# A change to a kernel

A Trainium2 kernel in raw Bass. Each change is traced through the code before it is run; then its result is given, and at the end why.

## The inputs

From the reference program:

~~~python
kernel_name = 'mk_macaron_d4_jaxref_r8_9ecdd6'
~~~

The reference program's inputs, by name, type and shape:

~~~text
L0_attn_x: float32 [4, 512, 128]
L0_attn_wq: float32 [128, 128]
L0_attn_bq: float32 [128]
L0_attn_wu: float32 [128, 128]
L0_attn_bu: float32 [128]
L0_ffn_router_w: float32 [128, 8]
L0_ffn_w0_kernel: float32 [8, 128, 688]
L0_ffn_w1_kernel: float32 [8, 128, 688]
L0_ffn_wo_kernel: float32 [8, 688, 128]
L1_attn_attention_mask: int32 [4, 512]
L1_attn_Wk: float32 [128, 128]
L1_attn_bk: float32 [128]
L1_attn_Wka: float32 [128, 128]
L1_attn_bka: float32 [128]
L1_attn_Wv: float32 [128, 128]
L1_attn_bv: float32 [128]
L1_attn_gamma: float32 [128]
L1_attn_beta: float32 [128]
L1_ffn_w1_w: float32 [512, 128]
L1_ffn_w1_s: float32 [512]
L1_ffn_w2_w: float32 [512, 128]
L1_ffn_w2_s: float32 [512]
L1_ffn_h1_w: float32 [512, 512]
L1_ffn_h1_s: float32 [512]
L1_ffn_h2_w: float32 [512, 512]
L1_ffn_h2_s: float32 [512]
L1_ffn_w3_w: float32 [128, 512]
L1_ffn_w3_s: float32 [128]
L2_attn_Wq: float32 [128, 128]
L2_attn_bq: float32 [128]
L2_attn_Wk: float32 [128, 128]
L2_attn_bk: float32 [128]
L2_attn_Wv: float32 [128, 128]
L2_attn_bv: float32 [128]
L2_attn_Wo: float32 [128, 128]
L2_attn_bo: float32 [128]
L2_ffn_Wr: float32 [128, 8]
L2_ffn_br: float32 [8]
L2_ffn_W_up: float32 [4, 128, 341]
L2_ffn_b_up: float32 [4, 341]
L2_ffn_W_down: float32 [8, 341, 128]
L2_ffn_b_down: float32 [8, 128]
L3_attn_w_q: float32 [128, 128]
L3_attn_w_k: float32 [128, 128]
L3_attn_w_v: float32 [128, 128]
L3_attn_w_o: float32 [128, 128]
L3_ffn_Wr: float32 [128, 8]
L3_ffn_br: float32 [8]
L3_ffn_W1: float32 [8, 128, 512]
L3_ffn_b1: float32 [8, 512]
L3_ffn_W2: float32 [8, 512, 256]
L3_ffn_b2: float32 [8, 256]
L3_ffn_W3: float32 [8, 256, 128]
L3_ffn_b3: float32 [8, 128]
~~~

## The kernel

This version passes the check below. Parts that the changes do not touch are left out, as marked.

~~~python
from contextlib import ExitStack
import numpy as np
import concourse.bass as bass
from concourse import mybir
ALU = mybir.AluOpType
ACT = mybir.ActivationFunctionType
F32 = mybir.dt.float32
BF16 = mybir.dt.bfloat16
F32R = mybir.dt.float32r
I32 = mybir.dt.int32
U32 = mybir.dt.uint32
X = mybir.AxisListType.X
EPS = 1e-5
NT = 16
CHUNKS = 4
# ... lines 16 to 20 left out
class Signal:
    def __init__(self, sem):
        self.sem, self.n, self.value, self.counted = sem, 0, {}, False
    def tick(self, *key):
        self.n += 1
        self.value[key] = self.n
        return self.sem, 1
# ... lines 28 to 31 left out
    def at(self, *key):
        return self.sem, self.value[key] if self.counted else 1
    def now(self):
        return self.sem, self.n
class Queue:
    def __init__(self, e, counting=False):
        self.e, self.passed, self.counting = e, {}, counting
    def wait_ge(self, sem, value):
        if value and self.passed.get(sem.name, 0) < value:
            self.passed[sem.name] = value
            self.e.wait_ge(sem, value)
class Counting:
    def __getattr__(self, name):
        return lambda *a, **k: self
class Stage:
    def __init__(self, pe, act, dve, pool, sp, banks=None, free=None):
# ... lines 48 to 59 stand in the diff
    e.matmul(o, l[0], r[0], start=start, stop=False)
    e.matmul(o, l[0], r[1], start=False, stop=False)
    return e.matmul(o, l[1], r[0], start=False, stop=stop)
def build(nc, ins, out):
    ctx = ExitStack()
    with ctx:
        signals = []
        def signal(name):
            signals.append(Signal(ctx.enter_context(nc.semaphore(name))))
            return signals[-1]
        sb = lambda n, s, d=F32: ctx.enter_context(nc.sbuf_tensor(n, s, d))
        wide = [ctx.enter_context(nc.psum_tensor(f"bank{i}", [128, 1024], F32))[:, :] for i in range(4)]
        bank = [wide[i // 2][:, i % 2 * 512:i % 2 * 512 + 512] for i in range(8)]
# ... lines 73 to 80 left out
        st = sb("st", [128, NT, 6])
# ... lines 82 to 85 left out
        def take(name, n, dt=F32):
            size = -(-n * (2 if dt == BF16 else 4) // 64) * 64
            a = nc.sbuf_base
            for lo, hi in sorted(mem["used"]):
                if a < hi and a + size > lo:
                    a = hi
            assert a + size <= nc.sbuf_top, (name, n, a + size, nc.sbuf_top)
            mem["n"] += 1
            mem["used"].append((a, a + size))
            return nc.alloc_sbuf_tensor_at(f"{name}{mem['n']}", [128, n], dt, offset=a)[:, :]
# ... lines 96 to 103 left out
        def cF(name):
            a, b = CF_AT[name]
            return cf[:, a:b]
# ... lines 107 to 109 left out
        ident, iota = cF("ident"), cF("iota")
        identb, tri, onesb = cB("ident"), cB("tri"), cB("ones")
# ... lines 112 to 117 left out
        pre_in = [signal("pre_in0"), signal("pre_in1")]
        step, steppool = signal("dve_step"), signal("pool_step")
        stage_end = signal("stage_end")
        xsum, var, rstd, xn_vector, xn_scalar = (signal(n) for n in ("xsum", "var", "rstd", "xn_vector", "xn_scalar"))
        feat, xt_set, route_mm, logits = (signal(n) for n in ("feat", "xt_set", "route_mm", "logits"))
        exp_set = signal("exp_set")
        w_hi, w_set, w_lo, x_hi, x_set, x_lo = (signal(n) for n in ("w_hi", "w_set", "w_lo", "x_hi", "x_set", "x_lo"))
        mask_set, rank, slot_set, one_hot, dispatched = (signal(n) for n in ("mask_set", "rank", "slot_set", "one_hot", "dispatched"))
        up_done, gelu_set, down_done, y_done = (signal(n) for n in ("up_done", "gelu_set", "down_done", "y_done"))
        def transpose(e, o, i):
            p = i.shape[0]
            return e.transpose(o, i, ident[0:p, 0:p] if i.dtype == F32 else identb[0:p, 0:p])
        def tile_key(m, t):
            return (m, t // 4) if t % 4 == 3 else (m, t // 4, t % 4)
        def scalar_norm(m):
# ... lines 133 to 142 stand in the diff
                a = e.bn_aggr(mv[:, t, :], st[:, t, :])
            a.then_inc(*var.tick(m, c))
        def stats_pool(q, m, c):
            e, k = q.e, slice(4 * c, 4 * c + 4)
            def chain(a):
                a.then_inc(*steppool.tick())
                q.wait_ge(*steppool.now())
            def root(r, v):
                chain(e.tensor_scalar(r, v, EPS, None, ALU.add))
                return e.tensor_tensor(r, r, cF("mhalf")[:, k], ALU.pow)
            q.wait_ge(*const_in.at())
            q.wait_ge(*var.at(m, c))
            if m == 4:
                chain(root(rs[:, k], mv[:, k, 1]))
                chain(e.tensor_tensor(sq[:, k], mv[:, k, 1], rs[:, k], ALU.mult))
                chain(e.tensor_tensor(sq[:, k], sq[:, k], rs[:, k], ALU.mult))
                chain(root(sq[:, k], sq[:, k]))
                e.tensor_tensor(rs[:, k], rs[:, k], sq[:, k], ALU.mult).then_inc(*rstd.tick(m, c))
            elif scalar_norm(m):
                e.tensor_scalar(nb[:, k], mv[:, k, 0], -1.0, None, ALU.mult)
                chain(root(rs[:, k], mv[:, k, 1]))
                e.tensor_tensor(nb[:, k], nb[:, k], rs[:, k], ALU.mult).then_inc(*rstd.tick(m, c))
            else:
                root(rs[:, k], mv[:, k, 1]).then_inc(*rstd.tick(m, c))
        def norm_dve(q, m, c):
            if not scalar_norm(m):
                q.wait_ge(*rstd.at(m, c))
                for t in range(4 * c, 4 * c + 4):
                    a = q.e.tensor_scalar(XN[m % 2][:, t, 0:128], x[:, t, :], mv[:, t, 0:1], rs[:, t:t + 1], ALU.subtract, ALU.mult)
                a.then_inc(*xn_vector.tick(m, c))
        def norm_act(q, m, c):
            if scalar_norm(m):
                q.wait_ge(*rstd.at(m, c))
                for t in range(4 * c, 4 * c + 4):
                    a = q.e.activation(XN[m % 2][:, t, 0:128], x[:, t, :], ACT.Identity, bias=nb[:, t:t + 1], scale=rs[:, t:t + 1])
# ... lines 178 to 186 left out
        def features_act(q, m, c, stage):
            q.wait_ge(*feat.at(m, c))
            q.e.copy(XT[m % 2][:, c * 512:(c + 1) * 512], bank[stage.banks[c]]).then_inc(*xt_set.tick(m, c))
        def finish_pe(q, m, c, stage, pre):
            if m < LAST:
                if c == 3:
                    pre.pe(q)
                if m != 4 and c >= 2:
                    features_pe(q, m, c - 2, stage)
        def finish_act(q, m, c, stage, pre):
            if m < LAST:
                if c > 0:
                    norm_act(q, m, c - 1)
                if c == 3 and m != 4:
                    pre.act(q)
# ... lines 202 to 215 stand in the diff
                if c == 3:
                    pre.pool(q)
                if c >= 2:
                    pre.halve_pool(q, c - 2)
        def finish_sp(q, m, c):
            if m == LAST:
                q.wait_ge(*xsum.at(m, c))
                q.e.dma_start(o_dram[:, 4 * c:4 * c + 4, :], x[:, 4 * c:4 * c + 4, :]).then_inc(*out_done.land())
        def begin_pe(q, m, stage, pre):
# ... lines 225 to 227 left out
            if pre.route is not None:
                stage.free(q, "logits")
                q.wait_ge(*pre_in[m % 2].at(m if pre.loaded is None else pre.loaded))
            for c in range(CHUNKS):
                if c >= 2:
                    features_pe(q, m, c, stage)
                if pre.route is not None:
                    q.wait_ge(*xt_set.at(m, c))
                    for t in range(4 * c, 4 * c + 4):
                        a = e.matmul(bank[stage.banks["logits"]][:, t * 8:t * 8 + 8], XT[m % 2][:, t * 128:(t + 1) * 128],
                                     pre.route, start=True, stop=True)
            if pre.route is not None:
                a.then_inc(*route_mm.tick(m))
        def begin_act(q, m, stage, pre):
            norm_act(q, m, 3)
            if m == 4:
                pre.act(q)
                return
            for c in (2, 3):
                features_act(q, m, c, stage)
            pre.halve_act(q, 2)
            if pre.route is not None:
# ... lines 250 to 257 stand in the diff
        def barrier(q, m, between=None):
            q.e.drain().then_inc(*stage_end.tick(m))
            if between is not None:
                between(q)
            q.wait_ge(stage_end.sem, 5 * (m + 1))
        def router_dve(q, n, lg, raw, tmp, mx):
            e = q.e
# ... lines 265 to 270 left out
            e.reciprocal(mx, mx).then_inc(*step.tick())
            q.wait_ge(*step.now())
            e.tensor_tensor(raw, tmp, bc8(mx), ALU.mult).then_inc(*step.tick())
            q.wait_ge(*step.now())
        def router_act(q, n, tmp):
            q.wait_ge(*step.at("shifted", n))
            q.e.activation(tmp, tmp, ACT.Exp, bias=0.0, scale=1.0).then_inc(*exp_set.tick(n))
        def argmax_dve(q, v, m, mx, tmp, vm):
# ... lines 279 to 283 left out
            e.tensor_tensor(tmp, tmp, te3(cF("ridx")), ALU.mult).then_inc(*step.tick())
# ... lines 285 to 295 left out
        def pre_l0(m):
# ... lines 297 to 302 left out
            def halve_act(q, c):
                q.wait_ge(*xn_set(m).at(m, c))
                q.e.copy(part(hi, c), part(xn, c)).then_inc(*x_hi.tick(m, c))
            def halve_pool(q, c):
                q.wait_ge(*x_hi.at(m, c))
                q.e.tensor_tensor(part(lo, c), part(xn, c), part(hi, c).bitcast(F32), ALU.subtract).then_inc(*x_lo.tick(m, c))
            return Pre(sp, (hi, lo), route=rw, halve_act=halve_act, halve_pool=halve_pool)
        def l0_ffn(n, pre, prepare):
            m = n + 1
            RING = 10
            xs = pre.buf
            first = len(mem["used"])
            w_in = [[twin("w", size) for size in (FH + 64, 640)] for _ in range(3)]
            wh = [[take("wh", size, F32R) for size in (FH + 64, 640)] for _ in range(2)]
            w_out = [twin("wo", 768) for _ in range(2)]
            woh = [take("woh", 768, F32R) for _ in range(2)]
            qr = [take("q", 512) for _ in range(4)]
# ... lines 320 to 327 left out
            d = [take("d", 512, F32R) for _ in range(8)]
            d += [z[:, i * 512:(i + 1) * 512] for z in (XTr[n % 2], XNr[n % 2]) for i in range(4)]
            both = take("xd", 8 * 1024, F32R)
            eoT = [take("eoT", 1024) for _ in range(2)]
# ... lines 332 to 349 left out
            def pe(q):
# ... lines 351 to 466 left out
                for c in range(CHUNKS):
                    if c >= 2:
                        q.wait_ge(*xsum.at(m, c - 2))
                        combine(c, 0, 4).then_inc(*y_done.tick(n, c))
                    finish_pe(q, m, c, stage, nxt)
            def act(q):
                e = q.e
                q.wait_ge(*step.at("shifted", n))
                e.activation(ex, diff, ACT.Exp, bias=0.0, scale=1.0).then_inc(*exp_set.tick(n))
                def split_in(i, k):
# ... lines 477 to 479 left out
                    e.copy(wh[i % 2][k], w_in[i % 3][k][0]).then_inc(*w_hi.tick(n, i, k))
                def split_out(i):
# ... lines 482 to 485 left out
                    e.copy(woh[i % 2][0:48, 640:], w_out[i % 2][0][0:48, 640:]).then_inc(*w_hi.tick(n, i, "out"))
# ... lines 487 to 506 left out
                def place(use):
                    if use[0] == "turn":
                        t = use[1]
                        q.wait_ge(*turned.at(n, t))
                        e.copy(d[t], bank[7]).then_inc(*ct_set.tick(n, t))
                    elif use[0] == "gates":
                        for h in range(2):
                            q.wait_ge(*rank.at(n, "gates", h))
                            e.copy(eoq[h], bank[6 + h]).then_inc(*ct_set.tick(n, "gates", h))
                    elif use[0] == "eo":
                        k, r = use[1:]
                        q.wait_ge(*gates_set.at(n, k, r))
                        e.copy(eo[:, k, 4 * r:4 * r + 4, 0, :], eoq[r].rearrange("p (g n) -> p g n", g=4)).then_inc(*eo_hi.tick(n, k, r))
# ... lines 520 to 541 left out
            def dve(q):
# ... lines 543 to 582 left out
                e.scalar_tensor_tensor(G[:, :, 0:8], ex, 0.5, bc8(mx), ALU.mult, ALU.mult).then_inc(*gates_set.tick(n, "tokens"))
                def product(i, f):
# ... lines 585 to 587 left out
                    e.tensor_tensor(v, v, up_bank(i, f)[1] if f < 5 else up_bank(i, f)[0][64:112, :], ALU.mult).then_inc(*mul_set.tick(n, i, f))
# ... lines 589 to 599 left out
                def weigh(k, r, p):
# ... lines 601 to 605 left out
                    e.tensor_tensor(eoq[r].rearrange("p (g n) -> p g n", g=4), p.rearrange("p (g n) -> p g n", g=4),
                                    gs[:, 4 * r:4 * r + 4, k:k + 1].to_broadcast([128, 4, 128]), ALU.mult).then_inc(*gates_set.tick(n, k, r))
# ... lines 608 to 640 left out
                for c in range(CHUNKS):
                    y = wide[c % 2].rearrange("p (t z n) -> p t z n", t=4, z=2)
                    xc = x[:, 4 * c:4 * c + 4, :]
                    q.wait_ge(*y_done.at(n, c))
                    chain(e.tensor_tensor(xc, xc, y[:, :, 0, :], ALU.add))
                    e.tensor_tensor(xc, xc, y[:, :, 1, :], ALU.add).then_inc(*xsum.tick(m, c))
# ... lines 647 to 724 left out
        def pre_l1(m):
# ... lines 726 to 744 left out
            def act(q):
                q.wait_ge(*pre_in[m % 2].at(m))
                for s in raw:
                    q.e.copy(W[s][0], raw[s]).then_inc(*w_hi.tick(m, s))
# ... lines 749 to 756 left out
        def l1_ffn(n, pre, prepare):
# ... lines 758 to 780 left out
            def pe(q):
                e = q.e
                def claim(use):
# ... lines 784 to 818 left out
            def act(q):
                e = q.e
                def halve_x(c):
                    if c >= 2:
                        q.wait_ge(*l1_b.at(n, c - 2, 3))
                    e.copy(xx[c % 2][0], xT[:, c * 512:(c + 1) * 512]).then_inc(*x_hi.tick(n, c))
                def claim(s, c, f):
# ... lines 826 to 834 left out
                def up(c):
                    for f in range(4):
                        t = claim("up", c, f)
                        q.wait_ge(*up_done.at(n, c, f))
                        e.activation(t, bank[place["a", c, f]], ACT.Silu, bias=0.0, scale=sc[:, 0, f:f + 1]).then_inc(*gelu_set.tick(n, "a", c, f))
                        h = refill("up", c)
                        q.wait_ge(*l1_q.at(n, "b", c, f))
                        e.copy(h[:, f * 512:(f + 1) * 512], t).then_inc(*l1_h_hi.tick(n, c, f))
                    if c + 1 < CHUNKS:
                        halve_x(c + 1)
                def h1(c):
                    for f in range(4):
                        t = claim("h1", c, f)
                        q.wait_ge(*l1_mid.at(n, "h1", c, f))
                        e.activation(t, bank[place["h1", c, f]], ACT.Gelu, bias=0.0, scale=sc[:, 2, f:f + 1]).then_inc(*gelu_set.tick(n, "h1", c, f))
                        g = refill("h1", c)
                        q.wait_ge(*gelu_set.now())
                        e.copy(g[:, f * 512:(f + 1) * 512], t).then_inc(*l1_g_hi.tick(n, c, f))
                def h2(c):
                    for f in range(4):
# ... lines 855 to 857 left out
                        e.activation(last[c % 2][:, f, :], bank[place["h2", c, f]], ACT.Gelu, bias=0.0,
# ... lines 859 to 869 left out
            def dve(q):
# ... lines 871 to 874 left out
                def lower(i, f, t, done):
                    s = slice(f * 512, (f + 1) * 512)
                    e.tensor_tensor(hr[i][1][:, s], t, hr[i][0][:, s].bitcast(F32), ALU.subtract).then_inc(*done)
                def up(c):
                    for f in range(4):
# ... lines 880 to 882 left out
                        e.scalar_tensor_tensor(t, bank[place["b", c, f]], sc[:, 1, f:f + 1], t, ALU.mult, ALU.mult).then_inc(*l1_q.tick(n, "b", c, f))
# ... lines 884 to 892 left out
                def down(c):
                    for j in range(4):
# ... lines 895 to 897 left out
                        e.scalar_tensor_tensor(y, bank[place["down", c, j]][:, 0:128], 0.5, s3, ALU.mult, ALU.mult).then_inc(*step.tick(n, "down", c, j))
                        q.wait_ge(*step.now())
                        e.tensor_tensor(x[:, t, :], x[:, t, :], y, ALU.add).then_inc(*xsum.tick(*tile_key(m, t)))
                    finish_dve(q, m, c, nxt)
# ... lines 902 to 914 left out
            def pool(q):
                q.wait_ge(*x_set.at(n, 2))
                for k in range(4):
                    nxt.early(q, k)
                for c in range(CHUNKS):
                    finish_pool(q, m, c, nxt)
            def sp(q):
                nxt.sp(q)
                for c in range(CHUNKS):
                    finish_sp(q, m, c)
                nxt.late(q)
            def free(q, what):
                if what == "logits":
                    q.wait_ge(*xsum.at(m, 3))
                elif what >= 2:
                    q.wait_ge(*xt_set.at(m, what - 2))
# ... lines 931 to 940 stand in the diff
            for c in range(CHUNKS):
                uses += [("x", c), ("k", c), ("v", c), ("w", c)]
                uses += [("o", c - 2)] if c > 1 else []
            uses += [("o", 2), ("o", 3)]
            place, before = turns(uses, 5)
            def sp(q):
                for o, s in ((wk, "WkT1"), (wka, "WkaT1"), (wv, "WvT1")):
                    q.e.dma_start(o, ins[s]).then_inc(*pre_in[m % 2].land(m))
                for i, s in enumerate(("gamma", "beta", "bk", "bka", "bv")):
                    q.e.dma_start(cols[:, i:i + 1], ins["L1_attn_" + s].rearrange("(p a) -> p a", a=1)).then_inc(*pre_in[m % 2].land(m))
# ... lines 951 to 958 stand in the diff
                q.wait_ge(*xn_set(m).at(m, c))
                for j in range(4):
                    a = transpose(q.e, p[:, j * 128:(j + 1) * 128], xn[:, 4 * c + j, :])
                a.then_inc(*w4_turn.tick(c))
            def turn_act(q, c):
                q.wait_ge(*pre_in[m % 2].at(m))
                q.wait_ge(*w4_turn.at(c))
                q.e.activation(xT[:, c * 512:(c + 1) * 512], bank[place["x", c]], ACT.Identity, bias=cols[:, 1:2],
                               scale=cols[:, 0:1]).then_inc(*w4_xt.tick("x", c))
            def project_pe(q, c):
                s = slice(c * 512, (c + 1) * 512)
                q.wait_ge(*pre_in[m % 2].at(m))
                p = claim(q, ("k", c))
                q.wait_ge(*w4_xt.at("x", c))
                q.e.matmul(p, wk, xT[:, s], start=True, stop=True).then_inc(*key_mm.tick("k", c))
                p = claim(q, ("v", c))
                q.e.matmul(p, wv, xT[:, s], start=True, stop=True).then_inc(*key_mm.tick("v", c))
                p = claim(q, ("w", c))
                q.wait_ge(*key_set.at("k", c))
                q.e.matmul(p, wka, keys[c % 2], start=True, stop=True).then_inc(*key_mm.tick("w", c))
            def project_act(q, c):
                s = slice(c * 512, (c + 1) * 512)
                q.wait_ge(*pre_in[m % 2].at(m))
                if c >= 2:
                    q.wait_ge(*kk_set.at(c - 2))
                q.wait_ge(*key_mm.at("k", c))
                q.e.activation(keys[c % 2], bank[place["k", c]], ACT.Identity, bias=cols[:, 2:3], scale=1.0).then_inc(*key_set.tick("k", c))
                q.wait_ge(*key_mm.at("v", c))
                q.e.activation(vals[:, s], bank[place["v", c]], ACT.Identity, bias=cols[:, 4:5], scale=1.0).then_inc(*key_set.tick("v", c))
                q.wait_ge(*step.at("bias"))
                q.wait_ge(*key_mm.at("w", c))
                q.e.activation(kw[:, s], bank[place["w", c]], ACT.Exp, bias=cols[:, 3:4], scale=128 ** -0.5).then_inc(*key_set.tick("w", c))
            def project_pool(q, c):
                s = slice(c * 512, (c + 1) * 512)
                q.wait_ge(*key_set.at("w", c))
                q.e.tensor_tensor(kk[:, s], kw[:, s], keys[c % 2], ALU.mult).then_inc(*kk_set.tick(c))
            def pe(q):
                q.wait_ge(*xsum.at(m, 3))
# ... lines 997 to 1015 stand in the diff
                def add(c):
# ... lines 1017 to 1024 stand in the diff
                        turn_pe(q, c + 1)
                        project_pe(q, c + 1)
                    if c > 0:
# ... lines 1028 to 1060 stand in the diff
                        add(c - 1)
                add(CHUNKS - 1)
            def pool(q):
                for c in range(CHUNKS):
                    if c + 1 < CHUNKS:
                        project_pool(q, c + 1)
                    if c > 0:
                        finish_pool(q, m, c - 1, nxt)
                finish_pool(q, m, CHUNKS - 1, nxt)
            def sp(q):
# ... lines 1071 to 1073 left out
                nxt.late(q)
# ... lines 1075 to 1084 left out
        def pre_l2(m):
            hi, lo = XNr[1 - m % 2], XTr[1 - m % 2]
            cut = lambda z, c: z[:, c * 512:(c + 1) * 512]
            def halve_act(q, c):
                q.wait_ge(*xt_set.at(m, c))
                q.e.copy(cut(hi, c), cut(XT[m % 2], c)).then_inc(*x_hi.tick(m, c))
            def halve_pool(q, c):
                q.wait_ge(*x_hi.at(m, c))
                q.e.tensor_tensor(cut(lo, c), cut(XT[m % 2], c), cut(hi, c).bitcast(F32), ALU.subtract).then_inc(*x_lo.tick(m, c))
            if m == L2_SECOND:
                return Pre(lambda q: None, l2_kept["buf"] + ((hi, lo),), route=l2_kept["wr"], halve_act=halve_act, halve_pool=halve_pool,
                           loaded=L2_FIRST)
# ... lines 1097 to 1113 left out
            def early(q, k):
                e = q.e
                q.wait_ge(*pre_in[m % 2].at(m))
                if k == 0:
                    e.tensor_copy(wuh, wu).then_inc(*w_lo.tick(m, "up high"))
                    q.wait_ge(*w_lo.now())
                    for g in range(4):
                        o = slice(g * FM, (g + 1) * FM)
                        a = e.tensor_tensor(wul[:, o], wu[:, o], wuh[:, o].bitcast(F32), ALU.subtract)
                    a.then_inc(*w_lo.tick(m, "up"))
                else:
                    r, o = slice(0, 128 if k < 3 else 86), slice((k - 1) * 1024, k * 1024)
                    e.tensor_copy(wdh[r, o], wd[r, o]).then_inc(*w_lo.tick(m, "down high", k))
                    q.wait_ge(*w_lo.now())
                    for h in range(2):
                        o = slice((k - 1) * 1024 + h * 512, (k - 1) * 1024 + h * 512 + 512)
# ... lines 1130 to 1132 left out
            l2_kept["buf"] = (wrb, bu, (wuh, wul), (wdh, wdl))
            return Pre(sp, l2_kept["buf"] + ((hi, lo),), route=wr, early=early, halve_act=halve_act, halve_pool=halve_pool, loaded=m)
        def l2_ffn(n, pre, prepare):
# ... lines 1136 to 1164 left out
            def pe(q):
# ... lines 1166 to 1180 left out
                def up(i, f):
# ... lines 1182 to 1188 left out
                    mm3(e, bank[k % 3][0:fn, :], part(whu, slice(None), slice(o, o + fn)),
                        part(xs, slice(None), cut)).then_inc(*up_done.tick(n, i, f))
# ... lines 1191 to 1217 left out
            def act(q):
                e = q.e
                router_act(q, n, tmp)
                def up(i, f):
# ... lines 1222 to 1226 left out
                    e.activation(z, bank[up_at[i, f] % 3][0:fn, :], ACT.Silu, bias=bu[0:fn, i % 4, f:f + 1]).then_inc(*gelu_set.tick(n, i, f))
                    if i >= 3:
                        q.wait_ge(*down_done.at(n, i - 3, 3))
                    q.wait_ge(*w_lo.at(n, "ones"))
                    q.wait_ge(*gelu_set.now())
                    e.copy(hl[i % 3][0][0:fn, o], z).then_inc(*l2_m_hi.tick(n, i, f))
                def save(i, p):
                    q.wait_ge(*down_done.at(n, i, 2 * p + 1))
                    e.copy(ysb[i][:, p * 512:(p + 1) * 512], y_bank(i, p)).then_inc(*l2_y.tick(n, i, p))
# ... lines 1236 to 1244 left out
            def dve(q):
# ... lines 1246 to 1272 left out
                e.tensor_tensor_scan(pref, cF("onesrow")[:, 0:128], eqT, 0.0, ALU.mult, ALU.add)
# ... lines 1274 to 1277 left out
                e.scalar_tensor_tensor(pref, gtT, 0.5, rawT, ALU.mult, ALU.mult).then_inc(*gate_set.tick(n))
                q.wait_ge(*counted.at(n, "gates"))
                chain(e.tensor_copy(gate, te3(bank[3][:, 0:128])))
                for i in range(16):
                    c, g = i // 4, i % 4
                    for h in range(2):
                        for j in range(4):
# ... lines 1285 to 1290 left out
                            e.scalar_tensor_tensor(x[:, t, :], y[:, h * 128:h * 128 + 128], gate[:, t, 2 * g + h:2 * g + h + 1], x[:, t, :],
                                                   ALU.mult, ALU.add).then_inc(*l2_add.tick(n, i, h, j))
                    if g == 3:
                        finish_dve(q, m, c, nxt, ready=l2_add.at(n, i, 1, 3))
            def pool(q):
                e = q.e
                for h, l in hl:
                    one = cF("onesrow")[64:128, :]
                    e.tensor_tensor(l[64:128, 1024:1536], one, one, ALU.subtract)
                    e.tensor_copy(h[64:128, 1024:1536], one).then_inc(*w_lo.tick(n, "ones"))
# ... lines 1301 to 1339 left out
        def l2_attn(n, pre, prepare):
# ... lines 1341 to 1357 left out
            def pe(q):
                e = q.e
                def claim(use):
# ... lines 1361 to 1402 left out
            def act(q):
                e = q.e
                def project(c):
                    q.wait_ge(*lin_neg.at("q", c))
                    e.activation(tq[:, sl(c)], tq[:, sl(c)], ACT.Exp, bias=0.0).then_inc(*pr_eq.tick(c))
                    q.wait_ge(*lin_neg.at("k", c))
                    e.activation(tk[:, sl(c)], tk[:, sl(c)], ACT.Exp, bias=0.0).then_inc(*pr_ek.tick(c))
                project(0)
                for c in range(CHUNKS):
# ... lines 1412 to 1414 left out
                    e.copy(o[:, sl(c)], bank[place["read", c]]).then_inc(*lin_o.tick(c))
# ... lines 1416 to 1418 left out
            def dve(q):
# ... lines 1420 to 1438 left out
                def outer(c):
                    q.wait_ge(*lin_outer.at(c))
                    e.tensor_tensor(kv[:, c * 128:(c + 1) * 128], bank[place["outer", c]][:, 0:128], cF("blockdiag"), ALU.mult).then_inc(*lin_kv.tick(c))
                def add(c):
                    xc = x[:, 4 * c:4 * c + 4, :]
                    q.wait_ge(*lin_out.at(c))
                    q.wait_ge(*pr_bias.at(c))
                    e.tensor_tensor(xc, xc, r4(bank[place["out", c]]), ALU.add).then_inc(*xsum.tick(m, c))
# ... lines 1447 to 1461 left out
            def pool(q):
                e = q.e
                def project(c):
# ... lines 1465 to 1467 left out
                    xc = x[:, 4 * c:4 * c + 4, :]
                    q.wait_ge(*xn_set(n).at(n, c))
                    q.wait_ge(*pre_in[n % 2].at(n))
                    e.tensor_tensor(xc, xc, bc4(bob), ALU.add).then_inc(*pr_bias.tick(c))
# ... lines 1472 to 1484 left out
            def free(q, what):
                if what == "logits":
                    q.wait_ge(*xsum.at(m, 3))
# ... lines 1488 to 1501 left out
        def pre_l3(m):
# ... lines 1503 to 1509 left out
            def halve_act(q, c):
                q.wait_ge(*xn_set(m).at(m, c))
                q.e.copy(cut(hi, c), xn(c)).then_inc(*x_hi.tick(m, "in", c))
            def halve_pool(q, c):
# ... lines 1514 to 1516 left out
        def l3_ffn(n, pre, prepare):
# ... lines 1518 to 1527 left out
            n8, cum, n8b = take("n8", 8), take("cum", 8), take("n8b", 8)
# ... lines 1529 to 1550 left out
            def claim(q, use):
# ... lines 1552 to 1610 left out
            def act(q):
                e = q.e
                def weights(i):
                    q.wait_ge(*ex_load[i % 4].at(n, i))
                    e.copy(wh[i % 2][0][0], wb[i % 4][0]).then_inc(*w_hi.tick(n, i, 1))
                    if i >= 2:
                        q.wait_ge(*down_done.at(n, i - 2, 1))
                    e.copy(wh[i % 2][1][0], wb[i % 4][1].rearrange("p k n -> p (k n)")).then_inc(*w_hi.tick(n, i, 2))
                def fetch(i):
# ... lines 1620 to 1624 left out
                    e.copy(xr[i % 2][0], place["fetch", i, 0][:, 0:256]).then_inc(*x_hi.tick(n, i))
# ... lines 1626 to 1652 left out
            def dve(q):
# ... lines 1654 to 1668 left out
                chain(e.tensor_tensor_scan(cum, cF("onesrow")[:, 0:8], n8, 0.0, ALU.mult, ALU.add))
# ... lines 1670 to 1722 left out
                for c in range(CHUNKS):
                    xc, yc = (z[:, 4 * c:4 * c + 4, :].rearrange("p t n -> p (t n)") for z in (x, yg))
                    q.wait_ge(*y_back[c].at(n))
                    e.scalar_tensor_tensor(xc, yc, 0.5, xc, ALU.mult, ALU.add).then_inc(*xsum.tick(m, c))
# ... lines 1727 to 1819 left out
        def constant_rows(q, i, n, qq, kk):
            rows = ins["key_rows0" if n == 1 else "key_rows3"]
            q.e.dma_start(kk[72:72 + rows.shape[0], :].bitcast(F32), rows).then_inc(*rows_in[i].land(n))
            q.e.dma_start(qq[72:96, :].bitcast(F32), rows[0:24]).then_inc(*rows_in[i].land(n))
        def pre_attention(kind, m):
# ... lines 1825 to 1833 left out
            qq, kk, src = take("qq", 8192, BF16), take("kk", 8192, BF16), take("ks", 8192, BF16)
# ... lines 1835 to 1845 left out
            def act(q):
                q.wait_ge(*qk_mm.at(m, 0))
                q.e.activation(full, bank[7], ACT.Identity, bias=bcol, scale=1.0).then_inc(*qk_full.tick(m, 0))
                q.wait_ge(*qk_rem.at(m, 0))
                q.e.copy(parts[1], rem).then_inc(*qk_second.tick(m, 0))
                q.wait_ge(*qk_rest.at(m, 0))
                q.e.copy(parts[2], rem).then_inc(*qk_third.tick(m, 0))
# ... lines 1853 to 1860 left out
            def late(q):
# ... lines 1862 to 1864 left out
            def issue(q):
# ... lines 1866 to 1875 left out
        def attention(kind, n, pre, prepare):
# ... lines 1877 to 1989 left out
            def pe(q):
# ... lines 1991 to 2004 left out
                def stage_a(t, u):
                    qq, kk = pieces[(t // 4) % 2]
                    b, half = u // 2, u % 2
                    pieces_ready(q, t)
                    for j in range(2):
                        p = bank[place_a["a", t, u, j]]
                        f = before_a["a", t, u, j]
                        if f:
                            q.wait_ge(*(xsum.at(m, f[1]) if f[0] == "out" else (at_max if f[0] == "a" else at_oT).at(n, *f[1:])))
# ... lines 2014 to 2017 left out
                def put(t, b):
                    pt = mpt[t % 3].rearrange("p (b z) -> p b z", b=16)
                    p = claim_m(q, ("place", t, b))
                    q.wait_ge(*at_split.at(n, t))
                    for k in range(4):
                        a = e.matmul(p[96:K, k * 128:(k + 1) * 128], pt[:, b * 4 + k, :], identb, start=True, stop=True)
                    a.then_inc(*at_place.tick(n, t, b))
                def values(t):
                    kk = pieces[(t // 4) % 2][1]
# ... lines 2027 to 2033 left out
                def stage_b(t, u):
                    qq, kk = pieces[(t // 4) % 2]
# ... lines 2036 to 2114 left out
            def act(q):
                e = q.e
                def project(i, k):
                    rem, parts, full = sbuf[i]
                    if k == 0:
                        q.wait_ge(*qk_mm.at(n, i))
                        if kind == 0:
                            q.wait_ge(*pre_in[n % 2].at(n))
                            e.activation(full, bank[place_p["proj", i]], ACT.Identity, bias=bcol, scale=1.0).then_inc(*qk_full.tick(n, i))
                        else:
                            e.copy(parts[0], bank[place_p["proj", i]]).then_inc(*qk_high.tick(n, i))
                    elif k == 2:
                        q.wait_ge(*(run_rem if kind == 0 else qk_rem).at(n, i))
                        e.copy(parts[1], rem).then_inc(*qk_second.tick(n, i))
                    elif k == 4:
                        if kind == 0:
                            q.wait_ge(*run_rest.at(n, i))
                            e.copy(parts[2], rem).then_inc(*qk_third.tick(n, i))
                def put(t, b):
                    i_ = bank[7][96:K, :]
                    if kind == 0:
                        i_ = i_.rearrange("p (c t) -> p c t", c=16)
                    q.wait_ge(*at_place.at(n, t, b))
                    e.copy(queries(pieces[(t // 4) % 2][0][96:K], t, b), i_).then_inc(*at_mrow.tick(n, t, b))
                def values(t):
# ... lines 2140 to 2142 left out
                    e.copy(vq[t % 2], bank[7]).then_inc(*at_v.tick(n, t))
# ... lines 2144 to 2154 left out
                def turn(c, p):
# ... lines 2156 to 2158 left out
                    e.copy(otr[c % 2], p).then_inc(*at_oT.tick(n, c))
                for i, k in proj:
                    project(i, k)
                if kind == 3:
                    q.wait_ge(*ve_one.at(n))
                    for t in range(NT):
                        q.wait_ge(*ve_mm.at(n, t))
                        e.copy(ve[:, t, :, 0:8], bank[place_p["v", t]][:, 0:128].rearrange("p (h d) -> p h d", h=16)).then_inc(*ve_set.tick(n, t))
# ... lines 2167 to 2187 left out
            def dve(q):
# ... lines 2189 to 2215 left out
                def split(t):
# ... lines 2217 to 2222 left out
                    e.tensor_scalar(p0, v(mxa[t % 3]), -1.0, None, ALU.mult).then_inc(*step.tick())
                    q.wait_ge(*step.now())
                    e.scalar_tensor_tensor(v(mneg), v(mxa[t % 3]), -1.0, p0, ALU.mult, ALU.subtract).then_inc(*step.tick())
# ... lines 2226 to 2229 left out
                def close(t):
# ... lines 2231 to 2236 left out
                    e.reciprocal(rcs[t % 2], o.rearrange("p (c m) -> p c m", m=32)[:, :, 8]).then_inc(*at_rc.tick(n, t))
                def add(c, p):
                    xc = x[:, 4 * c:4 * c + 4, :]
# ... lines 2240 to 2242 left out
                    e.tensor_tensor(xc, xc, p.rearrange("p (t n) -> p t n", t=4), ALU.add).then_inc(*xsum.tick(m, c))
# ... lines 2244 to 2268 left out
            def pool(q):
                e = q.e
                def close(t):
                    dst = osb[:, t, :].rearrange("p (c d) -> p c d", d=8) if kind == 0 else osb[:, :, t * 8:t * 8 + 8]
                    q.wait_ge(*at_rc.at(n, t))
                    e.tensor_tensor(dst, ot[t % 2].rearrange("p (c m) -> p c m", m=32)[:, :, 0:8],
                                    rcs[t % 2].unsqueeze(2).to_broadcast([128, 16, 8]), ALU.mult).then_inc(*at_norm.tick(n, t))
                def add_bias(c):
                    xc = x[:, 4 * c:4 * c + 4, :]
                    q.wait_ge(*pre_in[n % 2].at(n))
                    e.tensor_tensor(xc, xc, bub.unsqueeze(1).to_broadcast([128, 4, 128]), ALU.add).then_inc(*at_bias.tick(n, c))
# ... lines 2280 to 2312 left out
            def sp(q):
# ... lines 2314 to 2341 left out
                else:
                    for side in range(2):
                        for j, ready in enumerate((qk_high, qk_second, run_third)):
                            q.wait_ge(*ready.at(n, 4 * side + 3))
# ... lines 2346 to 2366 left out
                nxt.late(q)
# ... lines 2368 to 2379 left out
        def prepare(m):
            if m == LAST:
                return Pre(lambda q: None, None)
# ... lines 2383 to 2387 left out
        nxt = first_pre = prepare(0)
# ... lines 2389 to 2394 left out
        def pe_program(q):
            for c in range(CHUNKS):
                finish_pe(q, 0, c, start, first_pre)
            begin_pe(q, 0, start, first_pre)
# ... lines 2399 to 2404 left out
        def act_program(q):
            for c in range(CHUNKS):
                finish_act(q, 0, c, start, first_pre)
            begin_act(q, 0, start, first_pre)
            barrier(q, 0)
            for n, (s, nxt) in enumerate(stages):
                s.act(q)
                if n + 1 < LAST:
                    begin_act(q, n + 1, s, nxt)
                    barrier(q, n + 1)
        def dve_program(q):
            q.wait_ge(*constb_in.at())
# ... lines 2417 to 2428 stand in the diff
                finish_pool(q, 0, c, first_pre)
            begin_pool(q, 0, first_pre)
            barrier(q, 0)
            for n, (s, nxt) in enumerate(stages):
                s.pool(q)
                if n + 1 < LAST:
                    begin_pool(q, n + 1, nxt)
                    barrier(q, n + 1)
        def sp_program(q):
# ... lines 2438 to 2442 left out
            first_pre.sp(q)
            barrier(q, 0)
            for n, (s, nxt) in enumerate(stages):
# ... lines 2446 to 2450 left out
                if n + 1 < LAST:
                    barrier(q, n + 1, nxt.issue)
# ... lines 2453 to 2460 left out
        def _(e):
            sp_program(Queue(e))
        @block.gpsimd
        def _(e):
            pool_program(Queue(e))
        @block.scalar
        def _(e):
            act_program(Queue(e))
        @block.vector
        def _(e):
            dve_program(Queue(e))
        @block.tensor
        def _(e):
            pe_program(Queue(e))
def constants():
    f, b = {}, {}
    r = np.arange(128)
    f["ident"] = np.eye(128)
# ... lines 2479 to 2483 left out
    f["onesrow"] = np.ones((128, 512))
# ... lines 2485 to 2487 left out
    b["ident"] = np.eye(128)
    b["tri"] = r[:, None] < r[None, :]
    b["ones"] = np.ones((128, 128))
# ... lines 2491 to 2497 left out
        at, o = {}, 0
# ... lines 2499 to 2554 left out
~~~

## The check

Each version is built for the chip and then run in the instruction-level simulator with its race detector on. The run must end, and the outputs must be finite and agree with the reference within bounds. A version can fail by a data race, a semaphore race, a deadlock, NaN or inf, wrong values, a read of memory that it has not written, or a refusal by the build. The simulator fills memory that was never written with NaN and refuses most reads of bytes that still belong to an earlier tile. The race detector takes semaphore waits and drains, with what follows from them, as order. Queue order serves between TensorE's matmuls and transposes, except in the row-tile case below; on another engine it does not order a compute instruction's write after an earlier compute instruction's read, whatever the distance. It also counts as data races, when nothing orders them, two engines on one PSUM bank and 32-partition quadrant, reads included; two matmuls from different row tiles of one tiling mode into one bank and quadrant; and two Pool instructions in which different Q7 cores both read or both write the same 16 partitions, the cores being counted from each operand's start partition. A wait on an engine's compute instruction covers its earlier compute instructions. Most reads of SBUF or PSUM bytes last written under another tensor's name are refused, padding included.

## Change 1, to the kernel above

~~~diff
--- before.py
+++ after.py
@@ -48,12 +48,12 @@
         self.pe, self.act, self.dve, self.pool, self.sp = pe, act, dve, pool, sp
         self.banks, self.free = banks, free
 class Pre:
-    def __init__(self, sp, buf, pe=None, act=None, dve=None, pool=None, late=None, issue=None, route=None, early=None, halve_act=None, halve_pool=None, loaded=None):
+    def __init__(self, sp, buf, pe=None, act=None, dve=None, pool=None, late=None, issue=None, route=None, early=None, halve_act=None, halve_pool=None, loaded=None, closing_dve=None):
         nothing = lambda q: None
         none = lambda q, c: None
         self.sp, self.buf, self.route, self.loaded = sp, buf, route, loaded
         self.early, self.halve_act, self.halve_pool = (f or none for f in (early, halve_act, halve_pool))
-        self.pe, self.act, self.dve, self.pool, self.late, self.issue = (f or nothing for f in (pe, act, dve, pool, late, issue))
+        self.pe, self.act, self.dve, self.pool, self.late, self.issue, self.closing_dve = (f or nothing for f in (pe, act, dve, pool, late, issue, closing_dve))
 def turns(uses, n):
     return ({u: i % n for i, u in enumerate(uses)}, {u: uses[i - n] if i >= n else None for i, u in enumerate(uses)})
 def mm3(e, o, l, r, start=True, stop=True):
@@ -133,10 +133,10 @@
             return m in (1, 5, 7, 9, 10)
         def xn_set(m):
             return xn_scalar if scalar_norm(m) else xn_vector
-        def stats_dve(q, m, c):
+        def stats_dve(q, m, c, of=None):
             e = q.e
             for t in range(4 * c, 4 * c + 4):
-                a = e.bn_stats(st[:, t, :], x[:, t, :])
+                a = e.bn_stats(st[:, t, :], x[:, t, :] if of is None else of[:, t % 4 * 128:t % 4 * 128 + 128])
             a.then_inc(*step.tick())
             q.wait_ge(*step.now())
             for t in range(4 * c, 4 * c + 4):
@@ -202,14 +202,14 @@
                 if m != 4 and c >= 2:
                     features_act(q, m, c - 2, stage)
                     pre.halve_act(q, c - 2)
-        def finish_dve(q, m, c, pre, ready=None):
+        def finish_dve(q, m, c, pre, ready=None, of=None):
             if m < LAST:
                 if c == 3:
                     pre.dve(q)
                 if c > 0:
                     norm_dve(q, m, c - 1)
                 q.wait_ge(*(ready or xsum.at(m, c)))
-                stats_dve(q, m, c)
+                stats_dve(q, m, c, of)
         def finish_pool(q, m, c, pre):
             if m < LAST:
                 stats_pool(q, m, c)
@@ -250,8 +250,9 @@
                 q.wait_ge(*route_mm.at(m))
                 q.e.copy(lg_sb[:, :], bank[stage.banks["logits"]][:, 0:128]).then_inc(*logits.tick(m))
             pre.halve_act(q, 3)
-        def begin_dve(q, m):
+        def begin_dve(q, m, pre):
             norm_dve(q, m, 3)
+            pre.closing_dve(q)
         def begin_pool(q, m, pre):
             for c in (2, 3):
                 pre.halve_pool(q, c)
@@ -931,10 +932,12 @@
             stage = Stage(pe, act, dve, pool, sp, {0: 6, 1: 7, 2: 6, 3: 7, "logits": 0}, free)
             return stage, nxt
         w4_turn, w4_xt, key_mm, key_set = (signal(n) for n in ("w4_turn", "w4_xt", "key_mm", "key_set"))
-        kk_set, pool_set, back_turn = signal("kk_set"), signal("pool_set"), signal("back_turn")
+        kk_set, pool_set, back_sum, x_put = signal("kk_set"), signal("pool_set"), signal("back_sum"), signal("x_put")
         def pre_l1_attn(m):
             wk, wka, wv, cols = take("wk", 128), take("wka", 128), take("wv", 128), take("cols", 5)
             vals, kw, kk = (take(s, 2048) for s in ("vals", "kw", "kk"))
+            cum = [take("cum", 512)]
+            exp_table = take("exp", 1)
             keys = [take("keys", 512) for _ in range(2)]
             xn, xT = XN[m % 2], XT[m % 2]
             uses = []
@@ -951,8 +954,7 @@
             def claim(q, use):
                 b = before[use]
                 if b:
-                    q.wait_ge(*{"x": w4_xt, "k": key_set, "v": key_set, "w": key_set, "o": xsum}[b[0]].at(
-                        *((m + 1, b[1]) if b[0] == "o" else b)))
+                    q.wait_ge(*{"x": w4_xt, "k": key_set, "v": key_set, "w": key_set, "o": x_put}[b[0]].at(*b))
                 return bank[place[use]]
             def turn_pe(q, c):
                 p = claim(q, ("x", c))
@@ -997,19 +999,30 @@
                 turn_pe(q, 0)
                 project_pe(q, 0)
             def act(q):
+                q.wait_ge(*pre_in[m % 2].at(m))
+                q.e.activation(exp_table, cols[:, 0:1], ACT.Exp, bias=0.0)
                 turn_act(q, 0)
                 project_act(q, 0)
             def dve(q):
                 q.wait_ge(*pre_in[m % 2].at(m))
                 q.e.tensor_scalar(cols[:, 3:4], cols[:, 3:4], 128 ** -0.5, None, ALU.mult).then_inc(*step.tick("bias"))
+            def weight_sums(q, c):
+                s = slice(c * 512, (c + 1) * 512)
+                q.wait_ge(*key_set.at("w", c))
+                q.e.tensor_tensor_scan(cum[c], cF("onesrow"), kw[:, s], 0.0, ALU.mult, ALU.add).then_inc(*step.tick())
+                q.wait_ge(*step.now())
+                q.e.reciprocal(cum[c], cum[c]).then_inc(*step.tick("sums", c))
+            def closing_dve(q):
+                weight_sums(q, 0)
             def pool(q):
                 project_pool(q, 0)
-            return Pre(sp, (cols, vals, kw, kk, place, claim, turn_pe, turn_act, project_pe, project_act, project_pool),
-                       pe=pe, act=act, dve=dve, pool=pool)
+            return Pre(sp, (vals, kw, kk, cum, place, claim, turn_pe, turn_act, project_pe, project_act, project_pool, weight_sums),
+                       pe=pe, act=act, dve=dve, pool=pool, closing_dve=closing_dve)
         def l1_attn(n, pre, prepare):
             m = n + 1
-            cols, vals, kw, kk, place, claim, turn_pe, turn_act, project_pe, project_act, project_pool = pre.buf
-            cum, pr = take("cum", 2048), take("pr", 2048)
+            vals, kw, kk, cum, place, claim, turn_pe, turn_act, project_pe, project_act, project_pool, weight_sums = pre.buf
+            pr = take("pr", 2048)
+            cum += [take("cum", 512) for _ in range(3)]
             nxt = prepare(m)
             ones = cF("onesrow")
             def pe(q):
@@ -1017,8 +1030,9 @@
                     p = claim(q, ("o", c))
                     q.wait_ge(*pool_set.at(c))
                     for j in range(4):
-                        a = transpose(q.e, p[:, j * 128:(j + 1) * 128], pr[:, c * 512 + j * 128:c * 512 + (j + 1) * 128])
-                    a.then_inc(*back_turn.tick(c))
+                        q.e.matmul(p[:, j * 128:(j + 1) * 128], ident, x[:, 4 * c + j, :], start=True, stop=False)
+                        a = q.e.matmul(p[:, j * 128:(j + 1) * 128], pr[:, c * 512 + j * 128:c * 512 + (j + 1) * 128], ident, start=False, stop=True)
+                    a.then_inc(*back_sum.tick(c))
                     finish_pe(q, m, c, stage, nxt)
                 for c in range(CHUNKS):
                     if c + 1 < CHUNKS:
@@ -1028,33 +1042,34 @@
                         add(c - 1)
                 add(CHUNKS - 1)
             def act(q):
+                def put(c):
+                    q.wait_ge(*back_sum.at(c))
+                    q.e.copy(x[:, 4 * c:4 * c + 4, :].rearrange("p t n -> p (t n)"), bank[place["o", c]]).then_inc(*x_put.tick("o", c))
+                    q.wait_ge(*x_put.now())
                 for c in range(CHUNKS):
                     if c + 1 < CHUNKS:
                         turn_act(q, c + 1)
                         project_act(q, c + 1)
                     if c > 0:
+                        put(c - 1)
                         finish_act(q, m, c - 1, stage, nxt)
+                put(CHUNKS - 1)
                 finish_act(q, m, CHUNKS - 1, stage, nxt)
             def dve(q):
                 e = q.e
                 def pool_keys(c):
                     s = slice(c * 512, (c + 1) * 512)
-                    q.wait_ge(*key_set.at("w", c))
-                    e.tensor_tensor_scan(cum[:, s], ones, kw[:, s], 0.0, ALU.mult, ALU.add).then_inc(*step.tick())
+                    if c > 0:
+                        weight_sums(q, c)
+                    q.wait_ge(*step.at("sums", c))
+                    q.wait_ge(*kk_set.at(c))
+                    e.tensor_tensor(kk[:, s], kk[:, s], cum[c], ALU.mult).then_inc(*step.tick())
                     q.wait_ge(*step.now())
-                    e.reciprocal(cum[:, s], cum[:, s]).then_inc(*step.tick())
+                    e.tensor_tensor_scan(cum[c], ones, kk[:, s], 0.0, ALU.mult, ALU.add).then_inc(*step.tick())
                     q.wait_ge(*step.now())
-                    q.wait_ge(*kk_set.at(c))
-                    e.tensor_tensor(kk[:, s], kk[:, s], cum[:, s], ALU.mult).then_inc(*step.tick())
-                    q.wait_ge(*step.now())
-                    e.tensor_tensor_scan(cum[:, s], ones, kk[:, s], 0.0, ALU.mult, ALU.add).then_inc(*step.tick())
-                    q.wait_ge(*step.now())
-                    e.tensor_tensor(pr[:, s], cum[:, s], vals[:, s], ALU.mult).then_inc(*pool_set.tick(c))
+                    e.tensor_tensor(pr[:, s], cum[c], vals[:, s], ALU.mult).then_inc(*pool_set.tick(c))
                 def add(c):
-                    xc = x[:, 4 * c:4 * c + 4, :].rearrange("p t n -> p (t n)")
-                    q.wait_ge(*back_turn.at(c))
-                    e.tensor_tensor(xc, xc, bank[place["o", c]], ALU.add).then_inc(*xsum.tick(m, c))
-                    finish_dve(q, m, c, nxt)
+                    finish_dve(q, m, c, nxt, ready=back_sum.at(c), of=bank[place["o", c]])
                 for c in range(CHUNKS):
                     pool_keys(c)
                     if c > 0:
@@ -2417,12 +2432,12 @@
             q.e.tensor_copy(cb[:, :], cb0).then_inc(*step.tick("consts"))
             for c in range(CHUNKS):
                 finish_dve(q, 0, c, first_pre, ready=x_in[c].at())
-            begin_dve(q, 0)
+            begin_dve(q, 0, first_pre)
             barrier(q, 0)
             for n, (s, nxt) in enumerate(stages):
                 s.dve(q)
                 if n + 1 < LAST:
-                    begin_dve(q, n + 1)
+                    begin_dve(q, n + 1, nxt)
                     barrier(q, n + 1)
         def pool_program(q):
             for c in range(CHUNKS):
~~~

### Trace

1. The hunks, in order.
- `Pre` gains a `closing_dve` hook.
- `stats_dve` gains `of`: `bn_stats` may read a PSUM bank instead of `x`.
- `finish_dve` passes `of` on.
- `begin_dve` calls `pre.closing_dve` before the barrier.
- `back_turn` becomes `back_sum`; new signal `x_put`.
- `pre_l1_attn` takes `cum[0]` (512 fp32) and `exp_table` (1 fp32).
- `claim` for an earlier "o" use waits on `x_put` instead of `xsum`.
- `act` of the pre-stage gains an Exp into `exp_table`; `weight_sums` holds the first scan and the reciprocal; chunk 0 runs in `closing_dve`.
- `l1_attn` takes `pr`, then three more `cum` pieces.
- TensorE `add`: two matmuls per 128 columns into the "o" bank replace the transpose; tick `back_sum`.
- ScalarE `put(c)` copies the "o" bank into `x`; VectorE `add(c)` loses its add and its `xsum.tick`, and takes statistics from the "o" bank.
- `dve_program` passes the pre-stage to `begin_dve`.

2. Bank placement. `uses` runs x0,k0,v0,w0 (0-3), x1..w1 (4-7), x2..w2 (8-11), o0 (12), x3..w3 (13-16), o1 (17), o2 (18), o3 (19). With `i % 5`: o0 bank 2, o1 bank 2, o2 bank 3, o3 bank 4. `before` is five places back: o0←w1, o1←o0, o2←x3, o3←k3. Only o1 claims through `x_put.at("o", 0)`, and `put` ticks exactly the key `("o", c)`.

3. The new matmuls. `matmul(p_j, ident, x_tile)` gives ident.T @ x = x in [token, feature]; `matmul(p_j, pr_j, ident)` gives pr_j.T, the old transpose. The sum equals the old `xc + bank`. Does `start=True` at j=1 spoil j=0? The Trainium skill, page "PSUM — Partial Sum Buffer", says a first matmul clears the written-bits of the bank, not the data. Group j=0 is closed with `stop=True` before j=1 starts, and matmuls complete in program order, so its data stand. All operands are fp32 in SBUF and the output is 128 fp32 columns of one bank.

4. TensorE reading `x` chunk c. Its last writer is the preceding stage, before `barrier(q, n)`, which drains and waits for all five engines. The next writer is `put(c)`, behind `q.wait_ge(*back_sum.at(c))`, a tick on the last matmul of the chunk. Read and overwrite of `x` are ordered by that wait.

5. Who reads the "o" bank after `back_sum`? ScalarE: `q.wait_ge(*back_sum.at(c))`, then `q.e.copy(x[...], bank[place["o", c]])`, all 128 partitions, 512 columns. VectorE: `finish_dve(q, m, c, nxt, ready=back_sum.at(c), of=bank[place["o", c]])`, which waits on `ready` and then runs four `bn_stats` on `of[:, t % 4 * 128 : ...]`, all 128 partitions. Both are released by the same increment. Before the change VectorE alone read this bank.

6. Is one reader ordered behind the other, c = 0, bank 2? First direction: VectorE after `put(0)`. VectorE order is `pool_keys(0)`, `pool_keys(1)`, `add(0)`. Its latest waits that follow ScalarE: `key_set.at("w", 1)` in `weight_sums`, `kk_set.at(1)`, which follows the same tick through GpSimd, and `back_sum.at(0)`, before which TensorE waited for `key_set.at("k", 2)` in `project_pe(2)`. ScalarE order is turn/project(1), then turn/project(2), `put(0)`. The ticks ("w", 1) and ("k", 2) lie before `put(0)`, so they cover nothing of the copy. In `finish_dve` with c = 0 neither `pre.dve` (c == 3 only) nor `norm_dve` (c > 0) runs. No line on VectorE waits on `x_put`.

7. Second direction: `put(0)` after the `bn_stats`. ScalarE's waits before `put(0)` are `w4_turn`, `key_mm`, `kk_set.at(0)`, `step.at("bias")`, `pre_in` and `back_sum.at(0)`. `back_sum(0)` follows `pool_set.at(0)`, ticked by VectorE in `pool_keys(0)`, earlier than `add(0)`. `step.at("bias")` comes from the previous stage. The first result that follows the statistics and reaches ScalarE is GpSimd's `rstd.at(m, 0)` in `norm_act`, issued from `finish_act(q, m, 1, ...)`, after `put(1)`. Neither direction is ordered. The same PSUM page states that two engines on one bank and quadrant collide, read against read included, whatever the columns, and the check counts this as a data race. The fault stands at c = 0.

8. Middle and last trips. c = 1: VectorE runs `pool_keys(2)`, `add(1)`; `key_set("w", 2)` precedes `put(0)` and so `put(1)`. Stage m = 5 has `scalar_norm` true, so `norm_dve` adds no wait. Bank 2 again has two free readers. c = 3: `add(3)` and `put(3)` meet on bank 4; the body of `nxt.dve` is left out and is not needed for the finding.

9. Reuse of bank 2. TensorE's claim of o1 waits on `x_put.at("o", 0)`, covering ScalarE's read of o0, and on `pool_set.at(1)`, ticked in `pool_keys(1)`, which VectorE issues before `add(0)`. The matmuls of o1 are therefore unordered with the `bn_stats` of o0 on bank 2. The removed wait on `xsum` had covered the VectorE reader. This is a second race, write against read, met later than step 7.

10. The removed `xsum.tick(m, c)` for m = 5. Printed users: `finish_dve` now takes `ready`; `finish_sp` acts only at `LAST`; `norm_act` reads `x` on ScalarE after `put`, which ends with `q.wait_ge(*x_put.now())`, so that read is ordered. `begin_pe` calls `stage.free(q, "logits")` when the next stage has a route; the `free` of this stage lies in lines 1075-1084, left out, so a lookup of `xsum.at(5, 3)` cannot be judged.

11. `weight_sums(q, 0)` in `closing_dve`. It waits on `key_set.at("w", 0)`. For m = 4 ScalarE runs `pre.act` in `begin_act`, TensorE runs `pre.pe` in `finish_pe` at c == 3, and `step.at("bias")` is ticked by `pre.dve` in `finish_dve` c == 3, before `begin_dve`. No wait points back to `closing_dve`, so there is no cycle. `cum[0]` is written by the scan, then `step.now()` guards the in-place reciprocal. `pool_keys` waits on `step.at("sums", c)` before reading `cum[c]`, and on `step.now()` before the second scan overwrites it. `cum +=` extends the list that `weight_sums` closes over, so `cum[1..3]` resolve.

12. The Exp into `exp_table` reads `cols[:, 0:1]` after `pre_in`; the VectorE write touches `cols[:, 3:4]`, other bytes. Nothing reads `exp_table`, and the stage-end drain covers the write. Space: `cum` totals 8192 bytes as before, with 2048 + 64 bytes taken one stage earlier; the total against `nc.sbuf_top` cannot be formed from the printed lines.

13. Weighing. Steps 6 and 7 give a conflict that holds on every schedule: ScalarE's copy and VectorE's `bn_stats` on bank 2 after `back_sum.at(0)`, with no wait between them. Step 9 adds a second race on the same bank. A build refusal through unseen lines (steps 10, 12) is possible but unsupported by printed code. The version is expected to fail by a data race, a PSUM bank conflict in `l1_attn` at chunk 0.

Verdict before the run: it fails with a data race (chance of passing: 3 in 100).

### Result

The version failed with a data race.

~~~text
PsumBankConflict: PSUM bank conflict (core 0): DVE READ(bank1) and the earlier Activation READ(bank1) both use PSUM bank 2, partitions 0-31, and nothing orders them: the earlier instruction is Activation instruction #758 and engine DVE is only synchronized with Activation instructions through #755.
Prior Instruction I-5078 : ACT TensorCopy wait:S[back_sum]>=1 out=[dt.float32@x_set:[[2048, 128], [1, 512]]] in=[dt.float32@bank1_set:[[1024, 128], [1, 512]]]  update:S[x_put]++1
Current Instruction I-9411 : DVE BNStats wait:S[back_sum]>=1 out=[dt.float32@st_set:[[96, 128], [1, 6]]] in=[dt.float32@bank1_set:[[1024, 128], [1, 128]]] 
~~~

## Trying a fix

Steps 5 to 7 found this: ScalarE's copy (#758) and VectorE's BNStats both wait only for back_sum>=1 and read bank 2, while VectorE is synchronized through #755. Step 9 found the second race, at the claim of o1. This repair orders the readers and makes TensorE wait for the later one.

~~~diff
--- before.py
+++ after.py
@@ -955,5 +955,6 @@
                 b = before[use]
                 if b:
-                    q.wait_ge(*{"x": w4_xt, "k": key_set, "v": key_set, "w": key_set, "o": x_put}[b[0]].at(*b))
+                    q.wait_ge(*{"x": w4_xt, "k": key_set, "v": key_set, "w": key_set, "o": var}[b[0]].at(
+                        *((m + 1, b[1]) if b[0] == "o" else b)))
                 return bank[place[use]]
             def turn_pe(q, c):
@@ -1070,5 +1071,5 @@
                     e.tensor_tensor(pr[:, s], cum[c], vals[:, s], ALU.mult).then_inc(*pool_set.tick(c))
                 def add(c):
-                    finish_dve(q, m, c, nxt, ready=back_sum.at(c), of=bank[place["o", c]])
+                    finish_dve(q, m, c, nxt, ready=x_put.at("o", c), of=bank[place["o", c]])
                 for c in range(CHUNKS):
                     pool_keys(c)
~~~

Waiting for x_put puts each BNStats behind the copy of its chunk. The var tick follows the statistics, so o1's claim covers both readers of bank 2. The new waits could close a cycle, but put waits for no statistics, and var(5, 0) needs only projections and put(0), all issued before add(1) on TensorE. No space is added. Left-out bank assignments of this stage, or another fault hidden behind the first, remain the main risk. Chance of passing: 88 in 100.

The patched version passed the check.

The pass confirms that the patched version builds, ends and is free of the reported conflict; it was not run on a chip. It cures the fault: one bank reader follows the other, and the claim waits for the later. The statistics still come from the bank, but lose their overlap with `put(c)`. Neither hunk was tested alone.

The forecast's "needs only projections and put(0)" is false: `pool_keys` also has `q.wait_ge(*kk_set.at(c))`, on GpSimd's products. Nor does TensorE issue `put(0)`; it issues `add(0)`, on which that copy waits. "Put waits for no statistics" holds only for `put(0)`: `put(1)` waits for `back_sum.at(1)`, whose matmuls follow the claim's wait for `var.at(5, 0)`. There is still no cycle, because `var(5, 0)` needs `put(0)` and nothing of chunk 1's `add` or `put`.

## Why change 1 failed

The deciding rule stands in the check and on the Trainium skill page "PSUM — Partial Sum Buffer": two engines on one bank and quadrant collide, reads against reads included. Before the change VectorE's add was the only reader of the "o" result, and `claim` held o1 behind its `xsum` tick. That page reports an error status and mostly wrong data for colliding reads, so a chip is harmed when the two reads overlap.

The trace in hindsight. Steps 5 to 7 decided it, and they hold. Step 10 rested on the left-out `free` of the stage and step 12 on an unformed space total; both doubts are settled, since the patched version builds and passes with the same allocations and without the `xsum.tick`. Step 8 left the body of `nxt.dve` unseen; the pass shows that it closes no cycle with the new waits. The second race of step 9 and the conflict of step 8 at c = 1 follow from the code, but no run reported them: the failing run stopped at chunk 0. For c = 3 the unseen body of `nxt.dve` leaves the unpatched order open. The patch orders the readers of every chunk and the writer of step 9.

To carry over. When a change lets a second engine read a PSUM bank in the same 32-partition quadrant, check that one read is ordered behind the other, directly or through other waits, since the producer's tick alone orders neither. Check also that the next writer there is ordered behind every reader.
